# GroupNorm plus LoRA-merged 3x3 convolution with residual, as a row-wise Winograd F(4,3) kernel on split fp16, hand-synchronised across five engines

A Trainium2 kernel in raw Bass, reviewed for correctness before it was run.

## The reference

~~~python
import numpy as np
import jax
import jax.numpy as jnp
def _softmax(x, axis=-1):
    return jax.nn.softmax(x, axis=axis)
def _gelu(x):
    return jax.nn.gelu(x, approximate=True)
def _silu(x):
    return jax.nn.silu(x)
def _sigmoid(x):
    return jax.nn.sigmoid(x)
def _layernorm(x, axis=-1, eps=1e-5):
    m = jnp.mean(x, axis=axis, keepdims=True)
    v = jnp.var(x, axis=axis, keepdims=True)
    return (x - m) / jnp.sqrt(v + eps)
def _scatter_add(tgt, idx, src, axis=0):
    return tgt.at[idx].add(src)
def _segment_sum(src, seg, n):
    return jax.ops.segment_sum(src, seg, n)
kernel_name = 'mk_conv_preact_d1_conv_nchw256_4ff3ec'
def setup_inputs(seed: int = 0):
    np.random.seed(seed)
    _w = jnp.asarray
    def _rec_inputs():
        import jax
        import jax.numpy as jnp
        _gk = jax.random.key(seed)
        x = -0.0003972 + 0.9999 * jax.random.normal(jax.random.fold_in(_gk, 1), (8, 256, 80, 80), jnp.float32)
        return x
    x = _rec_inputs()
    def _L0_conv_setup():
        import jax, jax.numpy as jnp
        import numpy as np
        RANK = 8
        ALPHA = 16.0
        SCALING = ALPHA / RANK
        K = 3
        STRIDE = (1, 1)
        PAD = ((1, 1), (1, 1))
        IN_CH, OUT_CH = (256, 256)
        B, H, W = (8, 80, 80)
        def _conv(x, w):
            return jax.lax.conv_general_dilated(x, w, window_strides=STRIDE, padding=PAD, dimension_numbers=('NCHW', 'OIHW', 'NCHW'))
        key = jax.random.key(seed)
        k1, k2, k3, k4 = jax.random.split(key, 4)
        x = jax.random.normal(k1, (B, IN_CH, H, W), dtype=jnp.float32)
        W0 = jax.random.normal(k2, (OUT_CH, IN_CH, K, K), dtype=jnp.float32) * 0.02
        lora_A = jax.random.normal(k3, (RANK, IN_CH * K * K), dtype=jnp.float32) / np.sqrt(RANK)
        lora_B = jax.random.normal(k4, (OUT_CH, RANK), dtype=jnp.float32) * 0.02
        return {'x': x, 'W0': W0, 'lora_A': lora_A, 'lora_B': lora_B}
    _L0_conv_all = _L0_conv_setup()
    _L0_conv_in = {k: v for k, v in _L0_conv_all.items() if k in ('W0', 'lora_A', 'lora_B', )}
    del _L0_conv_all
    return {
        "x": x,
        "L0_conv_W0": _L0_conv_in["W0"],
        "L0_conv_lora_A": _L0_conv_in["lora_A"],
        "L0_conv_lora_B": _L0_conv_in["lora_B"],
    }
def reference(x, L0_conv_W0, L0_conv_lora_A, L0_conv_lora_B):
    import jax
    import jax.numpy as jnp
    def _L0_conv_ref(x, W0, lora_A, lora_B):
        import jax, jax.numpy as jnp
        import numpy as np
        RANK = 8
        ALPHA = 16.0
        SCALING = ALPHA / RANK
        K = 3
        STRIDE = (1, 1)
        PAD = ((1, 1), (1, 1))
        IN_CH, OUT_CH = (256, 256)
        B, H, W = (8, 80, 80)
        def _conv(x, w):
            return jax.lax.conv_general_dilated(x, w, window_strides=STRIDE, padding=PAD, dimension_numbers=('NCHW', 'OIHW', 'NCHW'))
        base_out = _conv(x, W0)
        in_ch = x.shape[1]
        A_kern = lora_A.reshape(RANK, in_ch, K, K)
        low = _conv(x, A_kern)
        delta = jnp.einsum('or,brhw->bohw', lora_B, low)
        return base_out + SCALING * delta
    def _gn(v, G=32, eps=1e-5):
        B_, C_, H_, W_ = v.shape
        g = v.reshape(B_, G, C_ // G, H_, W_)
        m = jnp.mean(g, axis=(2, 3, 4), keepdims=True)
        s = jnp.var(g, axis=(2, 3, 4), keepdims=True)
        return ((g - m) / jnp.sqrt(s + eps)).reshape(v.shape)
    def _ln_c(v, eps=1e-6):
        m = jnp.mean(v, axis=1, keepdims=True)
        s = jnp.var(v, axis=1, keepdims=True)
        return (v - m) / jnp.sqrt(s + eps)
    def _ln_t(v, eps=1e-5):
        m = jnp.mean(v, axis=-1, keepdims=True)
        s = jnp.var(v, axis=-1, keepdims=True)
        return (v - m) / jnp.sqrt(s + eps)
    def _to_tokens(v):
        B_, C_, H_, W_ = v.shape
        return v.reshape(B_, C_, H_ * W_).transpose(0, 2, 1)
    def _from_tokens(t, like):
        B_, C_, H_, W_ = like.shape
        return t.transpose(0, 2, 1).reshape(B_, C_, H_, W_)
    x = x + _L0_conv_ref(_gn(x), L0_conv_W0, L0_conv_lora_A, L0_conv_lora_B)
    return x
_drawn_inputs = setup_inputs
def setup_inputs(seed=0):
    import zlib
    import numpy as np
    out = dict(_drawn_inputs(seed))
    spreads = {}
    factors = {}
    for name, (base, spread) in spreads.items():
        noise = np.random.default_rng([zlib.crc32(name.encode()), seed]).standard_normal(out[name].shape)
        drawn = base * np.exp(spread * noise) if base else spread * noise
        out[name] = jnp.asarray(drawn.astype(out[name].dtype))
    for name, factor in factors.items():
        out[name] = (out[name] * factor).astype(out[name].dtype)
    return out
~~~

## The kernel

A first version; none has passed the check yet.

The kernel merges the LoRA update into the weights, then computes the 3x3 convolution as a vertical six-point transform with three horizontal taps. Weights and transformed inputs are each split into two fp16 parts, and three of the four products are accumulated in fp32 PSUM. Images stream as two half-planes through three SBUF slots. ScalarE gathers moments, centres, rounds and evacuates, while VectorE transforms, recombines and adds the result in place onto the centred input. Statistics for the next image run under the current one, and the group mean returns through the evacuation biases.

~~~python
from contextlib import ExitStack
import concourse.bass as bass
from concourse import mybir
ALU = mybir.AluOpType
ACT = mybir.ActivationFunctionType
AX_X = mybir.AxisListType.X
F32 = mybir.dt.float32
F16 = mybir.dt.float16
BF16 = mybir.dt.bfloat16
U32 = mybir.dt.uint32
P = 128
NB, CH, H, W = 8, 256, 80, 80
NC = CH // P
TAPS = 3
TILE_ROWS = 4
NJ = TILE_ROWS + TAPS - 1
HALF_ROWS = H // 2
HALF_TILES = HALF_ROWS // TILE_ROWS
SLOT_ROWS = HALF_ROWS + 2
BANK_TILES = 5
NG = HALF_TILES // BANK_TILES
BANK = BANK_TILES * W
PLANE = HALF_TILES * W
RANK = 8
LORA_SCALE = 2.0
GROUP = 8
EPS = 1e-5
PA, PB = 0.75, 1.5
A2, B2 = PA * PA, PB * PB
POINT_NORM = [A2 * B2] + [2 * A2 * (A2 - B2)] * 2 + [2 * B2 * (B2 - A2)] * 2 + [1.0]
PAIRS = [(1, 2), (3, 4), (0, 5)]
NP = len(PAIRS)
IMG_PAIRS = 2 * NP
U_SLOTS = 2
T_RING = 3
X_SCALE = 32.0
W_SCALE = 4096.0
W_ORDER = [(c, j) for pair in PAIRS for c in range(NC) for j in pair]
TRANSFORMED = 2 * 2 * NC
BASES = 2 * NC
ITEMS = 2 * NC
MIX = 20
FINALS = TILE_ROWS * NC
QUANTA = 4
MOMENTS = 3 * QUANTA
LINKS = 30
def build(nc, x, w0t, lora_at, lora_bt, out):
    x_v = x.rearrange("b (c p) h w -> b c p (h w)", p=P)
    out_v = out.rearrange("b (c p) h w -> b c p (h w)", p=P)
    with ExitStack() as ctx:
        def sb(name, shape, dt):
            return ctx.enter_context(nc.sbuf_tensor(name, shape, dt))
        def sem(name):
            return ctx.enter_context(nc.semaphore(name))
        xs = sb("xs", [P, 3, NC, SLOT_ROWS, W], F32)
        w_hi = sb("w_hi", [P, NC, NJ, TAPS, CH], F16)
        w_lo = sb("w_lo", [P, NC, NJ, TAPS, CH], F16)
        u = sb("u", [P, U_SLOTS, 2, 2, NC, HALF_TILES, W + 2], F16)
        work = sb("work", [P, 2 + T_RING, PLANE], F32)
        prod = sb("prod", [P, NC, 6, PLANE], F32)
        junk = sb("junk", [P, 2, HALF_ROWS // 2 * W], BF16)
        evac_scale = sb("evac_scale", [P, NJ], F32)
        w_ends = sb("w_ends", [P, 2], F32)
        w_ends_all = sb("w_ends_all", [P, 2], F32)
        w_max = sb("w_max", [P, 1], F32)
        w_power = sb("w_power", [P, 1], F32)
        w_inverse = sb("w_inverse", [P, 1], F32)
        w_scale = sb("w_scale", [P, 1], F32)
        sums = sb("sums", [P, NC, 2 * 2], F32)
        squares = sb("squares", [P, NC, 2 * 2], F32)
        neg_shift = sb("neg_shift", [P, NC], F32)
        neg_mean = sb("neg_mean", [P, NC], F32)
        var = sb("var", [P, NC], F32)
        std = sb("std", [P, NC], F32)
        small = sb("small", [P, 12, NC], F32)
        turn_in = sb("turn_in", [P, 32], F32)
        turned = sb("turned", [P, 32], F32)
        grouped = sb("grouped", [P, 4], F32)
        spread = sb("spread", [P, 32], F32)
        turn_out = sb("turn_out", [P, 32], F32)
        row_scale = sb("row_scale", [P, 2, NC], F32)
        bias = sb("bias", [P, 2, 4, NC], F32)
        ps = ctx.enter_context(nc.psum_tensor("ps", [P, 8, 512], F32))
        before = prod[:].rearrange("p c k n -> p (c k n)")
        w_end, a_end = NC * 9 * CH, (NC + 1) * 9 * CH
        w_full = before[:, 0:w_end].rearrange("p (c t n) -> p c t n", c=NC, t=9)
        lora_a = before[0:RANK, w_end:a_end].rearrange("r (t n) -> r t n", t=9)
        lora_b = before[0:RANK, a_end:a_end + CH]
        w_loaded = sem("w_loaded")
        lora_loaded = sem("lora_loaded")
        x_loaded = [[sem(f"x_loaded{s}{c}") for c in range(NC)] for s in range(3)]
        stored = [[sem(f"stored{s}{c}") for c in range(NC)] for s in range(3)]
        pads_zero = sem("pads_zero")
        turn_zero = sem("turn_zero")
        delta_ready = sem("delta_ready")
        merged = sem("merged")
        max_ready = sem("max_ready")
        max_all = sem("max_all")
        scale_step = sem("scale_step")
        scale_ready = sem("scale_ready")
        gbase_ready = sem("gbase_ready")
        g_ready = sem("g_ready")
        whi_ready = sem("whi_ready")
        wlo_ready = sem("wlo_ready")
        shift_sums = sem("shift_sums")
        shift_ready = sem("shift_ready")
        moments_ready = sem("moments_ready")
        stat_step = sem("stat_step")
        mean_ready = sem("mean_ready")
        var_ready = sem("var_ready")
        std_ready = sem("std_ready")
        norm_ready = sem("norm_ready")
        centred = sem("centred")
        base_ready = sem("base_ready")
        t_ready = sem("t_ready")
        hi_ready = sem("hi_ready")
        lo_ready = sem("lo_ready")
        pe_done = sem("pe_done")
        prod_ready = sem("prod_ready")
        mix_ready = sem("mix_ready")
        y_done = sem("y_done")
        def rows(slot, c, k):
            return xs[:, slot, c, k:k + TILE_ROWS * (HALF_TILES - 1) + 1:TILE_ROWS, :]
        def pair_no(i, s):
            return 2 * IMG_PAIRS * i + s
        def half_no(i, s):
            return 4 * i + s // NP
        def at_start(i, s, n):
            return isinstance(i, int) and pair_no(i, s) < n
        def slot_of(s):
            return 0 if s // NP % 2 == 0 else 1 + s // IMG_PAIRS % 2
        def plane(ap):
            return ap.rearrange("p (t w) -> p t w", w=W)
        def g_row(c, kh):
            return w_full[:, c, 3 * kh:3 * kh + 3, :].rearrange("p t n -> p (t n)")
        def g_tile(n):
            c, j = W_ORDER[n]
            if n >= TRANSFORMED:
                return g_row(c, 0 if j == 0 else TAPS - 1)
            return work[:, 1 + n % 4, 0:TAPS * CH]
        block = ctx.enter_context(nc.Block())
        @block.sync
        def _(sp):
            def load_top(b, c):
                sp.dma_start(xs[:, 0, c, 1:SLOT_ROWS, :].rearrange("p h w -> p (h w)"),
                             x_v[b, c, :, 0:(HALF_ROWS + 1) * W]).then_inc(x_loaded[0][c], 16)
            def load_bottom(b, par, c):
                sp.dma_start(xs[:, 1 + par, c, 0:SLOT_ROWS - 1, :].rearrange("p h w -> p (h w)"),
                             x_v[b, c, :, (HALF_ROWS - 1) * W:H * W]).then_inc(x_loaded[1 + par][c], 16)
            def store(b, slot, half, c):
                sp.dma_start(out_v[b, c, :, half * HALF_ROWS * W:(half + 1) * HALF_ROWS * W],
                             xs[:, slot, c, 1:HALF_ROWS + 1, :].rearrange("p h w -> p (h w)")
                             ).then_inc(stored[slot][c], 16)
            def images(i, last):
                for par in range(2):
                    b = 2 * i + par
                    more = not (last and par == 1)
                    if more:
                        for c in range(NC):
                            if not (isinstance(i, int) and i + par == 0):
                                sp.wait_ge(stored[2 - par][c], 16 * (i + par))
                            load_bottom(b + 1, 1 - par, c)
                    for c in range(NC):
                        sp.wait_ge(y_done, 2 * FINALS * b + FINALS - 2 + 2 * c)
                        store(b, 0, 0, c)
                    if more:
                        for c in range(NC):
                            sp.wait_ge(stored[0][c], 16 * (b + 1))
                        for c in reversed(range(NC)):
                            load_top(b + 1, c)
                    for c in range(NC):
                        sp.wait_ge(y_done, 2 * FINALS * b + 2 * FINALS - 2 + 2 * c)
                        store(b, 1 + par, 1, c)
            sp.dma_start(lora_a, lora_at).then_inc(lora_loaded, 16)
            sp.dma_start(lora_b, lora_bt).then_inc(lora_loaded, 16)
            sp.dma_start(w_full, w0t.rearrange("(c p) t n -> p c t n", p=P)).then_inc(w_loaded, 16)
            for c in range(NC):
                load_bottom(0, 0, c)
            for c in range(NC):
                load_top(0, c)
            images(0, False)
            with sp.Fori(1, NB // 2 - 1) as i:
                images(i, False)
            images(NB // 2 - 1, True)
            for c in range(NC):
                sp.wait_ge(stored[0][c], 16 * NB)
                for slot in (1, 2):
                    sp.wait_ge(stored[slot][c], 16 * (NB // 2))
        @block.gpsimd
        def _(pool):
            nc.gpsimd.memset(turn_in[:], 0.0).then_inc(turn_zero, 1)
            u_rows = u[:].rearrange("p s k l c t w -> p (s k l c t) w")
            nc.gpsimd.memset(u_rows[:, :, 0:1], 0.0).then_inc(pads_zero, 1)
            nc.gpsimd.memset(u_rows[:, :, W + 1:W + 2], 0.0).then_inc(pads_zero, 1)
            nc.gpsimd.memset(xs[:, 0, :, 0, :], 0.0).then_inc(pads_zero, 1)
            for slot in (1, 2):
                nc.gpsimd.memset(xs[:, slot, :, SLOT_ROWS - 1, :], 0.0).then_inc(pads_zero, 1)
            pool.wait_ge(max_ready, 2)
            nc.gpsimd.partition_all_reduce(w_ends_all[:], w_ends[:], P,
                                           bass.bass_isa.ReduceOp.absmax).then_inc(max_all, 1)
        @block.scalar
        def _(act):
            def unused(b, n):
                if n in (0, 1):
                    if not (isinstance(b, int) and b == 0):
                        act.wait_ge(moments_ready, MOMENTS * b - 1 + n)
                elif n < 6:
                    act.wait_ge(shift_sums, QUANTA * b + n - 1)
                else:
                    act.wait_ge(moments_ready, MOMENTS * b + n - 5)
                return junk[:, n % 2, :]
            def quarter(slot, c, p):
                return xs[:, slot, c, 1 + HALF_ROWS // 2 * p:1 + HALF_ROWS // 2 * (p + 1), :].rearrange(
                    "p h w -> p (h w)")
            def bottom_sum(b, par, loads, c, p):
                if p == 0:
                    act.wait_ge(x_loaded[1 + par][c], 16 * loads)
                nc.scalar.activation(unused(b, 2 * c + p), quarter(1 + par, c, p), ACT.Identity,
                                     accum_out=sums[:, c, p:p + 1]).then_inc(shift_sums, 1)
            def bottom_square(b, par, c, p):
                nc.scalar.activation(unused(b, 4 + 2 * c + p), quarter(1 + par, c, p), ACT.Square,
                                     bias=neg_shift[:, c:c + 1],
                                     accum_out=squares[:, c, p:p + 1]).then_inc(moments_ready, 1)
            def top_sum(b, c, p):
                if p == 0:
                    act.wait_ge(x_loaded[0][c], 16 * (b + 1))
                nc.scalar.activation(unused(b, 8 + 2 * c + p), quarter(0, c, p), ACT.Identity,
                                     accum_out=sums[:, c, 2 + p:3 + p]).then_inc(moments_ready, 1)
            def top_square(b, c, p):
                nc.scalar.activation(unused(b, 12 + 2 * c + p), quarter(0, c, p), ACT.Square,
                                     bias=neg_shift[:, c:c + 1],
                                     accum_out=squares[:, c, 2 + p:3 + p]).then_inc(moments_ready, 1)
            def centre(slot, c, p):
                r0 = (1 if slot == 0 else 0) + 21 * p
                part = xs[:, slot, c, r0:r0 + 21 - p, :]
                nc.scalar.activation(part, part, ACT.Identity, bias=neg_mean[:, c:c + 1]
                                     ).then_inc(centred, 1)
            def take_root(b):
                act.wait_ge(var_ready, b + 1)
                nc.scalar.activation(std[:], var[:], ACT.Sqrt).then_inc(std_ready, 1)
            def round_hi(i, s, n):
                c, k = n // 2, n % 2
                act.wait_ge(t_ready, ITEMS * pair_no(i, s) + n + 1)
                t = work[:, 2 + (ITEMS * s + n) % T_RING, :]
                nc.scalar.activation(u[:, s % U_SLOTS, k, 0, c, :, 1:W + 1], plane(t), ACT.Identity,
                                     scale=row_scale[:, s // IMG_PAIRS % 2, c:c + 1]).then_inc(hi_ready, 1)
            def evacuate(i, s, k):
                par, pair, j = s // IMG_PAIRS % 2, s % NP, PAIRS[s % NP][k]
                dest = {1: 0, 2: 1, 3: 3, 4: 4, 0: 3, 5: 5}[j]
                bias_at = {1: 0, 2: 1, 0: 2, 5: 3}.get(j)
                first = at_start(i, s, NP)
                half = half_no(i, s)
                for co in range(NC):
                    if co == 0:
                        if pair == 0 and not first:
                            act.wait_ge(mix_ready, MIX * half - (4 if k == 0 else 0))
                        if pair == 1 and k == 0 and not first:
                            act.wait_ge(y_done, FINALS * half)
                        if pair == 2:
                            act.wait_ge(y_done, FINALS * half + 2 + 2 * k)
                    act.wait_ge(pe_done, ITEMS * pair_no(i, s) + NC * k + co + 1)
                    src = ps[:, 4 * k + 2 * co:4 * k + 2 * co + 2, 0:BANK]
                    dst = prod[:, co, dest, :].rearrange("p (g n) -> p g n", g=NG)
                    if bias_at is None:
                        nc.scalar.activation(dst, src, ACT.Identity, scale=evac_scale[:, j:j + 1]
                                             ).then_inc(prod_ready, 1)
                    else:
                        nc.scalar.activation(dst, src, ACT.Identity, scale=evac_scale[:, j:j + 1],
                                             bias=bias[:, par, bias_at, co:co + 1]
                                             ).then_inc(prod_ready, 1)
            def step(i, s, rounds, stats):
                q, par = s % IMG_PAIRS, s // IMG_PAIRS % 2
                b = 2 * i + s // IMG_PAIRS
                quarters = [(c, p) for c in range(NC) for p in range(2)]
                extra = []
                if q == 0:
                    extra = [lambda c=c, p=p: centre(1 + par, c, p) for c, p in quarters]
                if stats and q == 1:
                    extra = [lambda c=c, p=p: bottom_sum(b + 1, 1 - par, i + 1 + par, c, p) for c, p in quarters]
                if stats and q == 3:
                    act.wait_ge(shift_ready, b + 2)
                    extra = [lambda c=c, p=p: bottom_square(b + 1, 1 - par, c, p) for c, p in quarters]
                if stats and q == 4:
                    extra = [lambda c=c, p=p: top_sum(b + 1, c, p) for c, p in quarters]
                    extra += [lambda c=c, p=p: top_square(b + 1, c, p) for c, p in quarters]
                if not at_start(i, s, 1):
                    evacuate(i, s - 1, 1)
                if stats and q == 5:
                    take_root(b + 1)
                    act.wait_ge(mean_ready, b + 2)
                    for c, p in quarters:
                        centre(0, c, p)
                    act.wait_ge(norm_ready, b + 2)
                for n in range(ITEMS):
                    if rounds:
                        round_hi(i, s + 1, n)
                    if extra:
                        extra.pop(0)()
                evacuate(i, s, 0)
                while extra:
                    extra.pop(0)()
            quarters = [(c, p) for c in range(NC) for p in range(2)]
            def round_w(n):
                c, j = W_ORDER[n]
                if n < TRANSFORMED:
                    act.wait_ge(g_ready, n + 1)
                nc.scalar.activation(w_hi[:, c, j, :, :].rearrange("p t n -> p (t n)"), g_tile(n),
                                     ACT.Identity, scale=w_scale[:]).then_inc(whi_ready, 1)
            for c, p in quarters:
                bottom_sum(0, 0, 1, c, p)
            act.wait_ge(shift_ready, 1)
            for c, p in quarters:
                bottom_square(0, 0, c, p)
            for c, p in quarters:
                top_sum(0, c, p)
            for c, p in quarters:
                top_square(0, c, p)
            act.wait_ge(scale_ready, 1)
            for n in range(len(W_ORDER)):
                round_w(n)
            take_root(0)
            act.wait_ge(mean_ready, 1)
            for c, p in quarters:
                centre(0, c, p)
            act.wait_ge(norm_ready, 1)
            for n in range(ITEMS):
                round_hi(0, 0, n)
            step(0, 0, True, True)
            with act.Fori(0, NB // 2 - 1) as i:
                for s in range(1, 13):
                    step(i, s, True, True)
            for s in range(1, 12):
                step(NB // 2 - 1, s, s < 11, s < IMG_PAIRS)
            evacuate(NB // 2 - 1, 2 * IMG_PAIRS - 1, 1)
        @block.vector
        def _(dve):
            linked = [0]
            def link(b, ins):
                linked[0] += 1
                ins.then_inc(stat_step, 1)
                dve.wait_ge(stat_step, LINKS * b + linked[0])
            def sm(n):
                return small[:, n, :]
            def shift(b):
                linked[0] = 0
                dve.wait_ge(shift_sums, QUANTA * (b + 1))
                link(b, nc.vector.tensor_tensor(sm(0), sums[:, :, 0], sums[:, :, 1], ALU.add))
                nc.vector.tensor_scalar(neg_shift[:], sm(0), -1.0 / (HALF_ROWS * W), None, ALU.mult
                                        ).then_inc(shift_ready, 1)
            def group_mean(b, src, dst):
                link(b, nc.vector.tensor_copy(turn_in[:, 0:NC], src))
                link(b, nc.vector.transpose(turned[:], turn_in[:]))
                link(b, nc.vector.tensor_reduce(grouped[:], turned[:].rearrange("p (g n) -> p g n", n=GROUP),
                                                AX_X, ALU.add))
                link(b, nc.vector.tensor_scalar(spread[:].rearrange("p (g n) -> p g n", n=GROUP),
                                                grouped[:, :, None].to_broadcast([P, 4, GROUP]),
                                                1.0 / GROUP, None, ALU.mult))
                link(b, nc.vector.transpose(turn_out[:], spread[:]))
                link(b, nc.vector.tensor_copy(dst, turn_out[:, 0:NC]))
            def statistics(b, par):
                dve.wait_ge(moments_ready, MOMENTS * (b + 1))
                link(b, nc.vector.tensor_reduce(sm(0), sums[:], AX_X, ALU.add))
                link(b, nc.vector.tensor_reduce(sm(1), squares[:], AX_X, ALU.add))
                link(b, nc.vector.tensor_scalar(sm(2), sm(0), 1.0 / (H * W), None, ALU.mult))
                link(b, nc.vector.tensor_tensor(sm(3), sm(2), neg_shift[:], ALU.add))
                link(b, nc.vector.tensor_tensor(sm(4), sm(3), sm(3), ALU.mult))
                link(b, nc.vector.scalar_tensor_tensor(out=sm(5), in0=sm(1), scalar=1.0 / (H * W), in1=sm(4),
                                                       op0=ALU.mult, op1=ALU.subtract))
                group_mean(b, sm(2), sm(6))
                nc.vector.tensor_scalar(neg_mean[:], sm(6), -1.0, None, ALU.mult).then_inc(mean_ready, 1)
                link(b, nc.vector.tensor_tensor(sm(7), sm(2), sm(6), ALU.subtract))
                link(b, nc.vector.tensor_tensor(sm(8), sm(7), sm(7), ALU.mult))
                link(b, nc.vector.tensor_tensor(sm(9), sm(8), sm(5), ALU.add))
                group_mean(b, sm(9), sm(10))
                nc.vector.tensor_scalar(var[:], sm(10), EPS, None, ALU.add).then_inc(var_ready, 1)
                for n, share in enumerate(((1 / A2 + 1 / PA) / 2, (1 / A2 - 1 / PA) / 2, 1 - 1 / A2, 1 - A2)):
                    link(b, nc.vector.tensor_scalar(bias[:, par, n, :], sm(6), share, None, ALU.mult))
                dve.wait_ge(std_ready, b + 1)
                link(b, nc.vector.reciprocal(sm(0), std[:]))
                link(b, nc.vector.tensor_tensor(sm(1), sm(0), sm(0), ALU.mult))
                link(b, nc.vector.tensor_tensor(sm(3), sm(1), var[:], ALU.mult))
                link(b, nc.vector.tensor_scalar(sm(4), sm(3), -0.5 * X_SCALE, 1.5 * X_SCALE, ALU.mult, ALU.add))
                nc.vector.tensor_tensor(row_scale[:, par, :], sm(0), sm(4), ALU.mult).then_inc(norm_ready, 1)
                assert linked[0] == LINKS, linked[0]
            def base(i, s, c):
                slot, pair = slot_of(s), s % NP
                if c == 0 and at_start(i, s, 1):
                    dve.wait_ge(pads_zero, 5)
                if pair == 0:
                    dve.wait_ge(centred, QUANTA * half_no(i, s) + 2 * c + 2)
                d = [rows(slot, c, k) for k in range(NJ)]
                near = -(A2 + B2)
                terms = [((d[2], -B2, d[4]), (d[1], -B2, d[3])),
                         ((d[2], -A2, d[4]), (d[1], -A2, d[3])),
                         ((d[2], near, d[4]), (d[3], near, d[5]))][pair]
                for n, (in0, scalar, in1) in enumerate(terms):
                    nc.vector.scalar_tensor_tensor(out=plane(work[:, n, :]), in0=in0, scalar=scalar, in1=in1,
                                                   op0=ALU.mult, op1=ALU.add).then_inc(base_ready, 1)
            def transform(i, s, c, k):
                slot, pair, n = slot_of(s), s % NP, 2 * c + k
                t = plane(work[:, 2 + (ITEMS * s + n) % T_RING, :])
                dve.wait_ge(base_ready, BASES * pair_no(i, s) + 2 * c + 2)
                if pair < 2:
                    p = (PA, PB)[pair] * (1 - 2 * k)
                    in0, scalar, in1 = plane(work[:, 1, :]), p, plane(work[:, 0, :])
                else:
                    in0, scalar, in1 = rows(slot, c, k), A2 * B2, plane(work[:, k, :])
                nc.vector.scalar_tensor_tensor(out=t, in0=in0, scalar=scalar, in1=in1,
                                               op0=ALU.mult, op1=ALU.add).then_inc(t_ready, 1)
            def round_lo(i, s, n):
                c, k = n // 2, n % 2
                t = plane(work[:, 2 + (ITEMS * s + n) % T_RING, :])
                dve.wait_ge(hi_ready, ITEMS * pair_no(i, s) + n + 1)
                nc.vector.scalar_tensor_tensor(out=u[:, s % U_SLOTS, k, 1, c, :, 1:W + 1], in0=t,
                                               scalar=row_scale[:, s // IMG_PAIRS % 2, c:c + 1],
                                               in1=u[:, s % U_SLOTS, k, 0, c, :, 1:W + 1],
                                               op0=ALU.mult, op1=ALU.subtract).then_inc(lo_ready, 1)
            def transform_pair(i, s):
                for c in range(NC):
                    base(i, s, c)
                    if c:
                        round_lo(i, s, 0)
                    transform(i, s, c, 0)
                    if c:
                        round_lo(i, s, 1)
                    transform(i, s, c, 1)
                round_lo(i, s, 2)
                round_lo(i, s, 3)
            def combine(i, s):
                slot, pair, half = slot_of(s), s % NP, half_no(i, s)
                M = [[prod[:, co, k, :] for k in range(6)] for co in range(NC)]
                def mixed(n):
                    dve.wait_ge(mix_ready, MIX * half + n)
                def stt(out, in0, scalar, in1):
                    return nc.vector.scalar_tensor_tensor(out=out, in0=in0, scalar=scalar, in1=in1,
                                                          op0=ALU.mult, op1=ALU.add)
                def finish(row, co, scalar, src):
                    y = rows(slot, co, 1 + row)
                    if scalar is None:
                        ins = nc.vector.tensor_tensor(y, plane(src), y, ALU.add)
                    else:
                        ins = stt(y, plane(src), scalar, y)
                    ins.then_inc(y_done, 1)
                for co in range(NC):
                    dve.wait_ge(prod_ready, ITEMS * pair_no(i, s) + NC + co + 1)
                    if pair == 0:
                        nc.vector.tensor_tensor(M[co][2], M[co][0], M[co][1], ALU.add).then_inc(mix_ready, 1)
                        nc.vector.tensor_tensor(M[co][1], M[co][0], M[co][1], ALU.subtract
                                                ).then_inc(mix_ready, 1)
                    elif pair == 1:
                        nc.vector.tensor_tensor(M[co][0], M[co][3], M[co][4], ALU.add).then_inc(mix_ready, 1)
                        nc.vector.tensor_tensor(M[co][4], M[co][3], M[co][4], ALU.subtract
                                                ).then_inc(mix_ready, 1)
                    else:
                        stt(M[co][1], M[co][4], (PB / PA) ** 3, M[co][1]).then_inc(mix_ready, 1)
                        nc.vector.tensor_tensor(M[co][2], M[co][0], M[co][2], ALU.add).then_inc(mix_ready, 1)
                if pair == 1:
                    for co in range(NC):
                        mixed(4 + 2 * co + 2)
                        stt(M[co][3], M[co][4], PB / PA, M[co][1]).then_inc(mix_ready, 1)
                    for co in range(NC):
                        stt(M[co][5], M[co][0], (PB / PA) ** 2, M[co][2]).then_inc(mix_ready, 1)
                    for co in range(NC):
                        mixed(9 + co)
                        finish(1, co, PA, M[co][3])
                    for co in range(NC):
                        mixed(11 + co)
                        finish(2, co, A2, M[co][5])
                if pair == 2:
                    for co in range(NC):
                        mixed(12 + 2 * co + 2)
                        nc.vector.tensor_tensor(M[co][3], M[co][2], M[co][3], ALU.add).then_inc(mix_ready, 1)
                        stt(M[co][5], M[co][1], PA ** 3, M[co][5]).then_inc(mix_ready, 1)
                    for co in range(NC):
                        mixed(16 + 2 * co + 2)
                        finish(0, co, None, M[co][3])
                        finish(3, co, None, M[co][5])
            def step(i, s, more, stats):
                q, par, b = s % IMG_PAIRS, s // IMG_PAIRS % 2, 2 * i + s // IMG_PAIRS
                if stats and q == 5:
                    statistics(b + 1, 1 - par)
                if not at_start(i, s, 1):
                    combine(i, s - 1)
                if stats and q == 2:
                    shift(b + 1)
                if more:
                    transform_pair(i, s + 1)
            dve.wait_ge(w_loaded, 16)
            for n in range(2 * 5):
                c, m = n // 5, n % 5
                dve.wait_ge(delta_ready, n + 1)
                part = w_full[:, c, 2 * m:min(2 * m + 2, 9), :].rearrange("p t n -> p (t n)")
                nc.vector.scalar_tensor_tensor(out=part, in0=ps[:, n % 8, 0:part.shape[1]], scalar=LORA_SCALE,
                                               in1=part, op0=ALU.mult, op1=ALU.add).then_inc(merged, 1)
            dve.wait_ge(merged, 10)
            for n, end in enumerate((ALU.max, ALU.min)):
                nc.vector.tensor_reduce(w_ends[:, n:n + 1], w_full.rearrange("p c t n -> p (c t n)"), AX_X, end
                                        ).then_inc(max_ready, 1)
            dve.wait_ge(max_all, 1)
            nc.vector.scalar_tensor_tensor(out=w_max[:], in0=w_ends_all[:, 0:1], scalar=1e-30,
                                           in1=w_ends_all[:, 1:2], op0=ALU.max, op1=ALU.max
                                           ).then_inc(scale_step, 1)
            dve.wait_ge(scale_step, 1)
            nc.vector.tensor_scalar(w_power[:].bitcast(U32), w_max[:].bitcast(U32), 0x7F800000, None,
                                    ALU.bitwise_and).then_inc(scale_step, 1)
            dve.wait_ge(scale_step, 2)
            nc.vector.reciprocal(w_inverse[:], w_power[:]).then_inc(scale_step, 1)
            for j in range(NJ):
                nc.vector.tensor_scalar(evac_scale[:, j:j + 1], w_power[:],
                                        1.0 / (W_SCALE * X_SCALE * POINT_NORM[j]), None, ALU.mult
                                        ).then_inc(scale_step, 1)
            dve.wait_ge(scale_step, 3)
            nc.vector.tensor_scalar(w_scale[:], w_inverse[:], W_SCALE, None, ALU.mult
                                    ).then_inc(scale_ready, 1)
            def lo_w(n):
                c, j = W_ORDER[n]
                dve.wait_ge(whi_ready, n + 1)
                hi = w_hi[:, c, j, :, :].rearrange("p t n -> p (t n)")
                nc.vector.scalar_tensor_tensor(out=w_lo[:, c, j, :, :].rearrange("p t n -> p (t n)"), in0=g_tile(n),
                                               scalar=w_scale[:], in1=hi, op0=ALU.mult,
                                               op1=ALU.subtract).then_inc(wlo_ready, 1)
            shift(0)
            dve.wait_ge(scale_ready, 1)
            for m in range(TRANSFORMED // 2):
                c, p = m % 2, (PA, PB)[m // 2]
                common = work[:, 0, 0:TAPS * CH]
                nc.vector.scalar_tensor_tensor(out=common, in0=g_row(c, 2), scalar=p * p, in1=g_row(c, 0),
                                               op0=ALU.mult, op1=ALU.add).then_inc(gbase_ready, 1)
                if m:
                    lo_w(2 * m - 2)
                    lo_w(2 * m - 1)
                dve.wait_ge(gbase_ready, m + 1)
                for k in range(2):
                    nc.vector.scalar_tensor_tensor(out=g_tile(2 * m + k), in0=g_row(c, 1),
                                                   scalar=p * (1 - 2 * k), in1=common,
                                                   op0=ALU.mult, op1=ALU.add).then_inc(g_ready, 1)
            for n in range(6, len(W_ORDER)):
                lo_w(n)
            statistics(0, 0)
            transform_pair(0, 0)
            step(0, 0, True, True)
            with dve.Fori(0, NB // 2 - 1) as i:
                for s in range(1, 13):
                    step(i, s, True, True)
            for s in range(1, 13):
                step(NB // 2 - 1, s, s < 11, s < IMG_PAIRS)
        @block.tensor
        def _(pe):
            pe.wait_ge(lora_loaded, 32)
            for n in range(10):
                c, m = n // 5, n % 5
                if n >= 8:
                    pe.wait_ge(merged, n - 7)
                for tap in range(2 * m, min(2 * m + 2, 9)):
                    mm = nc.tensor.matmul(ps[:, n % 8, (tap % 2) * CH:(tap % 2 + 1) * CH],
                                          lora_a[:, tap, c * P:(c + 1) * P], lora_b, start=True, stop=True)
                mm.then_inc(delta_ready, 1)
            pe.wait_ge(wlo_ready, NC * NJ)
            pe.wait_ge(pads_zero, 5)
            def multiply(Q, s):
                for k in range(2):
                    pe.wait_ge(lo_ready, ITEMS * Q + 3 + k)
                    for co in range(NC):
                        if not (isinstance(Q, int) and Q == 0):
                            pe.wait_ge(prod_ready, ITEMS * (Q - 1) + NC * k + co + 1)
                        terms = [(w, hl, ci, kw) for w, hl in ((w_hi, 0), (w_lo, 0), (w_hi, 1))
                                 for ci in range(NC) for kw in range(TAPS)]
                        for n, (w, hl, ci, kw) in enumerate(terms):
                            for g in range(NG):
                                mm = nc.tensor.matmul(
                                    plane(ps[:, 4 * k + 2 * co + g, 0:BANK]),
                                    w[:, ci, PAIRS[s % NP][k], kw, co * P:(co + 1) * P],
                                    u[:, s % U_SLOTS, k, hl, ci, g * BANK_TILES:(g + 1) * BANK_TILES, kw:kw + W],
                                    start=(n == 0), stop=(n == len(terms) - 1))
                        mm.then_inc(pe_done, 1)
            for s in range(IMG_PAIRS):
                multiply(s, s)
            with pe.Fori(1, NB) as b:
                for s in range(IMG_PAIRS):
                    multiply(IMG_PAIRS * b + s, s)
def kernel(x, L0_conv_W0, L0_conv_lora_A, L0_conv_lora_B):
    import numpy as np
    import concourse.bacc as bacc
    from concourse import mybir as mb
    from concourse.bass_utils import run_bass_kernel_spmd
    x = np.ascontiguousarray(x)
    w0t = np.ascontiguousarray(np.asarray(L0_conv_W0).transpose(1, 2, 3, 0).reshape(CH, 9, CH))
    lora_at = np.ascontiguousarray(np.asarray(L0_conv_lora_A).reshape(RANK, CH, 9).transpose(0, 2, 1))
    lora_bt = np.ascontiguousarray(np.asarray(L0_conv_lora_B).T)
    arrays = {"x_dram": x, "w0t_dram": w0t, "lora_at_dram": lora_at, "lora_bt_dram": lora_bt}
    nc = bacc.Bacc("TRN2", target_bir_lowering=False, num_devices=1)
    args = [nc.dram_tensor(name, a.shape, mb.dt.from_np(a.dtype), kind="ExternalInput").ap()
            for name, a in arrays.items()]
    out = nc.dram_tensor("out_dram", x.shape, mb.dt.from_np(x.dtype), kind="ExternalOutput").ap()
    build(nc, *args, out)
    r = run_bass_kernel_spmd(nc, [arrays], core_ids=[0])
    return r.results[0]["out_dram"]
~~~

## The check

The check is the build for the chip, then a run in the instruction-level simulator with its race detector on. The run must end, and the outputs must be finite and agree with the reference within bounds. The ways it can end:

A. it passes
B. a data race: two accesses to the same memory (SBUF, PSUM or DRAM) that nothing orders, a PSUM bank conflict among them
C. a semaphore race: a wait that different increments can meet, or an increment or clear that is not ordered with a wait and can change what the wait sees
D. deadlock or hang: instructions wait on each other for ever, whether the build finds the cycle, the simulator stops, or the run times out
E. NaN or inf turns up in an output or on the way
F. wrong values: finite, but they differ from the reference by more than the check allows
G. a read of memory that was never written or still holds another tile's data, or an access out of bounds
H. the build refuses the kernel: no space, an operand or instruction that the hardware rules do not allow, or a check of the builder such as low-precision accumulation
I. the chip stops the program with an error

## The review, before the run

**Mathematics.** With a=0.75 and b=1.5, `base` and `transform` give d4−b²d2 ± a(d3−b²d1) and its partners. `POINT_NORM` equals f′(p) at each finite point. `combine` rebuilds Σpᵏm, with m5 joining row 3. The bias shares sum to one mean for every output row: for row 3, a²+1−a². The halos are right: 41 rows are loaded, and the pad is row 0 (top) or row 41 (bottom).

**Space.** The large tensors take 80640+36864+26240+16000+38400+6400 = 204544 bytes per partition, and the small ones under 2 KB. The Trainium skill's SBUF page gives about 208 KiB usable, so this fits. `ps` is exactly eight banks.

**`prod`.**
- It first holds `w_full` and the LoRA factors. The first evacuation follows `pe.wait_ge(wlo_ready, NC * NJ)`, after every weight read.
- Each half makes 4+8+8 = 20 `mix_ready` increments.
- Plane 0 is last read at 16, which matches `MIX * half - 4`. Plane 1 is last read at 20.
- Plane 3 is reused after `y_done` 2 and plane 5 after 4. Pair 1 waits for `FINALS * half`.
- In the loop at i=0 these waits become ≥0, which is harmless.

**`u` and `work`.**
- `round_hi(s+1)` follows `evacuate(s-1, 1)`, so PE has finished with that `u` slot.
- Ring item m reuses the place of item m−3. `round_lo` of m−3 always precedes it, item 3 included, because `round_lo(0)` comes first.
- 48 mod 3 = 0, so the ring phase survives each loop trip.
- PE's `ITEMS * Q + 3 + k` covers lo items 0 and 2, then 1 and 3.

**PSUM.** Each (k, co) owns two banks. PE waits for `prod_ready` of the same (k, co) from the previous pair. Each bank's group opens with start on its first matmul. The delta matmuls share a bank on disjoint columns, each complete in itself, and reuse of banks 0 and 1 waits on `merged`.

**`xs` and DMA.** Stores wait for 6+2c of each half's eight `y_done`. Loads wait for `stored`. Slots 1 and 2 each take four stores and slot 0 takes eight, matching the final waits. `y` overwrites rows only after pair 2's transform of that half has been issued on VectorE.

**Statistics.** The links count 1+6+6+3+6+4+4 = 30. `neg_mean`, `neg_shift`, `var`, `std` and `sums` are each closed by a round trip between ScalarE and VectorE before rewriting. `bias` and `row_scale` alternate by image parity. The `junk` waits match the use two back: n=0 waits for 12b−1.

**Same-engine hazards.** VectorE read-after-write is always waited on, as the Trainium skill's VectorE page requires. Some write-after-read pairs carry no wait, such as `M[co][1]` being rewritten just after the sum reads it. Those rely on in-order execution.

**Deadlock.**
- At q=3, ScalarE waits for `shift_ready` before `evacuate(s-1, 1)`. VectorE issues that shift at q=2, after a combine needing only ScalarE's q=2 work.
- At q=5, `statistics` precedes `combine`. ScalarE evacuates q=4 and takes the root independently of that combine.
- `load_top` needs only VectorE's q=3 work. No cycle found.

**Semaphores.** Each counter has one producing engine or DMA stream. `lora_loaded` is waited on at its full 32.

**Numerics.** Scaled weights stay under 8192, or about 38900 after the b transform. Scaled inputs stay near 1000. Both fit fp16, and the dropped lo·lo term is about 2⁻²². `turn_in` is fully zeroed, so the transpose reads no unwritten bytes.

**Least trust.** `nc.gpsimd.memset(turn_in[:], 0.0).then_inc(turn_zero, 1)` has no waiter, yet `group_mean` writes and transposes `turn_in`. What orders them is indirect. The memset precedes `partition_all_reduce` in the same queue, and VectorE runs `dve.wait_ge(max_all, 1)` before `statistics(0, 0)`. By the Trainium skill's GPSIMD page, an instruction completes only when all eight cores are done, and each core takes instructions in order, so the ordering holds. `evac_scale` uses the same kind of argument through `scale_ready`. A detector that ignored in-order completion would report a race here. Builder risk remains in the loop-register waits and the partition reduction.

A 0.67, B 0.12, C 0.03, D 0.03, E 0.01, F 0.04, G 0.01, H 0.08, I 0.01

Forecast: A.

## The result

The version failed with a data race.

~~~text
RaceCondition: Single-core race (core 0)
WRITE(work) without proper synchronization with prior op READ(work) which is DVE instruction #27, but this WRITE is only synchronized with DVE instructions through #25.
Prior Instruction I-1257 : DVE TensorScalarPtr out=[dt.float32@work_set+1600:[[4000, 128], [1, 768]]] in=[dt.float32@prod_set+768:[[9600, 128], [1, 768]], -0.75, dt.float32@work_set:[[4000, 128], [1, 768]]] op0=AluOpType.mult reverse0=False op1=AluOpType.add reverse1=False apply_transpose=False is_tensor_scalar_addr=False is_scalar_tensor_tensor=True is_tensor_tensor_scan=False negate_second_output=False  update:S[g_ready]++1
Current Instruction I-1258 : DVE TensorScalarPtr out=[dt.float32@work_set:[[4000, 128], [1, 768]]] in=[dt.float32@prod_set+3840:[[9600, 128], [1, 768]], 0.5625, dt.float32@prod_set+2304:[[9600, 128], [1, 768]]] op0=AluOpType.mult reverse0=False op1=AluOpType.add reverse1=False apply_transpose=False is_tensor_scalar_addr=False is_scalar_tensor_tensor=True is_tensor_tensor_scan=False negate_second_output=False  update:S[gbase_ready]++1
~~~

## The repair

A later version passed the same check. Against the failing version:

~~~diff
--- before.py
+++ after.py
@@ -56,7 +56,8 @@
         w_hi = sb("w_hi", [P, NC, NJ, TAPS, CH], F16)
         w_lo = sb("w_lo", [P, NC, NJ, TAPS, CH], F16)
         u = sb("u", [P, U_SLOTS, 2, 2, NC, HALF_TILES, W + 2], F16)
-        work = sb("work", [P, 2 + T_RING, PLANE], F32)
+        common = sb("common", [P, NC, 2, PLANE], F32)
+        t_rows = sb("t_rows", [P, T_RING, PLANE], F32)
         prod = sb("prod", [P, NC, 6, PLANE], F32)
         junk = sb("junk", [P, 2, HALF_ROWS // 2 * W], BF16)
         evac_scale = sb("evac_scale", [P, NJ], F32)
@@ -137,7 +138,8 @@
             c, j = W_ORDER[n]
             if n >= TRANSFORMED:
                 return g_row(c, 0 if j == 0 else TAPS - 1)
-            return work[:, 1 + n % 4, 0:TAPS * CH]
+            tiles = (common[:, 1, 0, :], common[:, 1, 1, :], t_rows[:, 0, :], t_rows[:, 1, :])
+            return tiles[n % 4][:, 0:TAPS * CH]
         block = ctx.enter_context(nc.Block())
         @block.sync
         def _(sp):
@@ -241,7 +243,7 @@
             def round_hi(i, s, n):
                 c, k = n // 2, n % 2
                 act.wait_ge(t_ready, ITEMS * pair_no(i, s) + n + 1)
-                t = work[:, 2 + (ITEMS * s + n) % T_RING, :]
+                t = t_rows[:, (ITEMS * s + n) % T_RING, :]
                 nc.scalar.activation(u[:, s % U_SLOTS, k, 0, c, :, 1:W + 1], plane(t), ACT.Identity,
                                      scale=row_scale[:, s // IMG_PAIRS % 2, c:c + 1]).then_inc(hi_ready, 1)
             def evacuate(i, s, k):
@@ -386,30 +388,35 @@
                 slot, pair = slot_of(s), s % NP
                 if c == 0 and at_start(i, s, 1):
                     dve.wait_ge(pads_zero, 5)
+                    dve.wait_ge(wlo_ready, NC * NJ)
                 if pair == 0:
                     dve.wait_ge(centred, QUANTA * half_no(i, s) + 2 * c + 2)
+                if not at_start(i, s, 1):
+                    dve.wait_ge(t_ready, ITEMS * (pair_no(i, s) - 1) + 2 * c + 2)
                 d = [rows(slot, c, k) for k in range(NJ)]
                 near = -(A2 + B2)
                 terms = [((d[2], -B2, d[4]), (d[1], -B2, d[3])),
                          ((d[2], -A2, d[4]), (d[1], -A2, d[3])),
                          ((d[2], near, d[4]), (d[3], near, d[5]))][pair]
                 for n, (in0, scalar, in1) in enumerate(terms):
-                    nc.vector.scalar_tensor_tensor(out=plane(work[:, n, :]), in0=in0, scalar=scalar, in1=in1,
+                    nc.vector.scalar_tensor_tensor(out=plane(common[:, c, n, :]), in0=in0, scalar=scalar, in1=in1,
                                                    op0=ALU.mult, op1=ALU.add).then_inc(base_ready, 1)
             def transform(i, s, c, k):
                 slot, pair, n = slot_of(s), s % NP, 2 * c + k
-                t = plane(work[:, 2 + (ITEMS * s + n) % T_RING, :])
+                t = plane(t_rows[:, (ITEMS * s + n) % T_RING, :])
                 dve.wait_ge(base_ready, BASES * pair_no(i, s) + 2 * c + 2)
+                if not at_start(i, s, 1) or n >= T_RING:
+                    dve.wait_ge(lo_ready, ITEMS * pair_no(i, s) + n - T_RING + 1)
                 if pair < 2:
                     p = (PA, PB)[pair] * (1 - 2 * k)
-                    in0, scalar, in1 = plane(work[:, 1, :]), p, plane(work[:, 0, :])
+                    in0, scalar, in1 = plane(common[:, c, 1, :]), p, plane(common[:, c, 0, :])
                 else:
-                    in0, scalar, in1 = rows(slot, c, k), A2 * B2, plane(work[:, k, :])
+                    in0, scalar, in1 = rows(slot, c, k), A2 * B2, plane(common[:, c, k, :])
                 nc.vector.scalar_tensor_tensor(out=t, in0=in0, scalar=scalar, in1=in1,
                                                op0=ALU.mult, op1=ALU.add).then_inc(t_ready, 1)
             def round_lo(i, s, n):
                 c, k = n // 2, n % 2
-                t = plane(work[:, 2 + (ITEMS * s + n) % T_RING, :])
+                t = plane(t_rows[:, (ITEMS * s + n) % T_RING, :])
                 dve.wait_ge(hi_ready, ITEMS * pair_no(i, s) + n + 1)
                 nc.vector.scalar_tensor_tensor(out=u[:, s % U_SLOTS, k, 1, c, :, 1:W + 1], in0=t,
                                                scalar=row_scale[:, s // IMG_PAIRS % 2, c:c + 1],
@@ -418,12 +425,12 @@
             def transform_pair(i, s):
                 for c in range(NC):
                     base(i, s, c)
-                    if c:
-                        round_lo(i, s, 0)
-                    transform(i, s, c, 0)
-                    if c:
-                        round_lo(i, s, 1)
-                    transform(i, s, c, 1)
+                transform(i, s, 0, 0)
+                transform(i, s, 0, 1)
+                transform(i, s, 1, 0)
+                round_lo(i, s, 0)
+                round_lo(i, s, 1)
+                transform(i, s, 1, 1)
                 round_lo(i, s, 2)
                 round_lo(i, s, 3)
             def combine(i, s):
@@ -441,25 +448,31 @@
                     else:
                         ins = stt(y, plane(src), scalar, y)
                     ins.then_inc(y_done, 1)
-                for co in range(NC):
-                    dve.wait_ge(prod_ready, ITEMS * pair_no(i, s) + NC + co + 1)
-                    if pair == 0:
-                        nc.vector.tensor_tensor(M[co][2], M[co][0], M[co][1], ALU.add).then_inc(mix_ready, 1)
-                        nc.vector.tensor_tensor(M[co][1], M[co][0], M[co][1], ALU.subtract
-                                                ).then_inc(mix_ready, 1)
-                    elif pair == 1:
-                        nc.vector.tensor_tensor(M[co][0], M[co][3], M[co][4], ALU.add).then_inc(mix_ready, 1)
-                        nc.vector.tensor_tensor(M[co][4], M[co][3], M[co][4], ALU.subtract
-                                                ).then_inc(mix_ready, 1)
-                    else:
-                        stt(M[co][1], M[co][4], (PB / PA) ** 3, M[co][1]).then_inc(mix_ready, 1)
-                        nc.vector.tensor_tensor(M[co][2], M[co][0], M[co][2], ALU.add).then_inc(mix_ready, 1)
+                def both(out, k0, k1, op):
+                    for co in range(NC):
+                        nc.vector.tensor_tensor(M[co][out], M[co][k0], M[co][k1], op).then_inc(mix_ready, 1)
+                dve.wait_ge(prod_ready, ITEMS * (pair_no(i, s) + 1))
+                if pair == 0:
+                    if not at_start(i, s, NP):
+                        mixed(0)
+                    both(2, 0, 1, ALU.add)
+                    for co in range(NC):
+                        mixed(1 + co)
+                        nc.vector.tensor_tensor(M[co][1], M[co][0], M[co][1], ALU.subtract).then_inc(mix_ready, 1)
                 if pair == 1:
-                    for co in range(NC):
-                        mixed(4 + 2 * co + 2)
+                    mixed(4)
+                    both(0, 3, 4, ALU.add)
+                    for co in range(NC):
+                        mixed(5 + co)
+                        nc.vector.tensor_tensor(M[co][4], M[co][3], M[co][4], ALU.subtract).then_inc(mix_ready, 1)
+                    for co in range(NC):
+                        mixed(7 + co)
                         stt(M[co][3], M[co][4], PB / PA, M[co][1]).then_inc(mix_ready, 1)
+                    if not at_start(i, s, NP):
+                        dve.wait_ge(y_done, FINALS * half)
                     for co in range(NC):
                         stt(M[co][5], M[co][0], (PB / PA) ** 2, M[co][2]).then_inc(mix_ready, 1)
+                    dve.wait_ge(t_ready, ITEMS * NP * (half + 1))
                     for co in range(NC):
                         mixed(9 + co)
                         finish(1, co, PA, M[co][3])
@@ -467,13 +480,18 @@
                         mixed(11 + co)
                         finish(2, co, A2, M[co][5])
                 if pair == 2:
-                    for co in range(NC):
-                        mixed(12 + 2 * co + 2)
+                    mixed(12)
+                    for co in range(NC):
+                        stt(M[co][1], M[co][4], (PB / PA) ** 3, M[co][1]).then_inc(mix_ready, 1)
+                    both(2, 0, 2, ALU.add)
+                    for co in range(NC):
+                        mixed(15 + co)
                         nc.vector.tensor_tensor(M[co][3], M[co][2], M[co][3], ALU.add).then_inc(mix_ready, 1)
                         stt(M[co][5], M[co][1], PA ** 3, M[co][5]).then_inc(mix_ready, 1)
                     for co in range(NC):
-                        mixed(16 + 2 * co + 2)
+                        mixed(17 + 2 * co)
                         finish(0, co, None, M[co][3])
+                        mixed(18 + 2 * co)
                         finish(3, co, None, M[co][5])
             def step(i, s, more, stats):
                 q, par, b = s % IMG_PAIRS, s // IMG_PAIRS % 2, 2 * i + s // IMG_PAIRS
@@ -523,16 +541,20 @@
             dve.wait_ge(scale_ready, 1)
             for m in range(TRANSFORMED // 2):
                 c, p = m % 2, (PA, PB)[m // 2]
-                common = work[:, 0, 0:TAPS * CH]
-                nc.vector.scalar_tensor_tensor(out=common, in0=g_row(c, 2), scalar=p * p, in1=g_row(c, 0),
+                even = common[:, 0, m % 2, 0:TAPS * CH]
+                if m >= 2:
+                    dve.wait_ge(g_ready, 2 * m - 2)
+                nc.vector.scalar_tensor_tensor(out=even, in0=g_row(c, 2), scalar=p * p, in1=g_row(c, 0),
                                                op0=ALU.mult, op1=ALU.add).then_inc(gbase_ready, 1)
                 if m:
                     lo_w(2 * m - 2)
                     lo_w(2 * m - 1)
                 dve.wait_ge(gbase_ready, m + 1)
                 for k in range(2):
+                    if m >= 2:
+                        dve.wait_ge(wlo_ready, 2 * m + k - 3)
                     nc.vector.scalar_tensor_tensor(out=g_tile(2 * m + k), in0=g_row(c, 1),
-                                                   scalar=p * (1 - 2 * k), in1=common,
+                                                   scalar=p * (1 - 2 * k), in1=even,
                                                    op0=ALU.mult, op1=ALU.add).then_inc(g_ready, 1)
             for n in range(6, len(W_ORDER)):
                 lo_w(n)
~~~

## Which parts matter

Each of these was run through the same check:

- only the part of the repair at lines 444 to 471 (from `for co in range(NC):`) of the failing version: failed with a data race, as before
- the repair without its part at lines 444 to 471 (from `for co in range(NC):`) of the failing version: passed the check

## Why

The race is a write-after-read on one scratch plane between two VectorE instructions. It lies in the loop that builds the transformed weights:

`common = work[:, 0, 0:TAPS * CH]`

Every trip m writes this plane, and both tiles of that trip read it as `in1=common`. The only wait on the loop's own products is `dve.wait_ge(gbase_ready, m + 1)`. It orders the plane's write before the tiles' reads. Nothing orders the tiles' reads before the next trip's write.

The message can be counted out.
- The prior instruction has scalar -0.75, reads `prod_set+768` (`g_row(0, 1)`) and writes `work_set+1600`, which is plane 2. That is `g_tile(1)`: m=0, k=1.
- The current instruction has scalar 0.5625 and reads offset 3840, which is 2304 + 1536, `g_row(1, 2)`. That is the plane's write at m=1.
- Before the loop VectorE issues ten merges, two reductions, `w_max`, `w_power`, `w_inverse`, six `evac_scale`, `w_scale` and two in `shift(0)`: 24 instructions.
- The plane's write at m=0 is therefore #25, and the tiles are #26 and #27. The wait for `gbase_ready` 1 covers "through #25". The next write follows #27 with no wait between.

At m=1 `lo_w(0)` and `lo_w(1)` would have supplied an order, since `lo_w(1)` waits for `whi_ready` 2 and ScalarE's `round_w(1)` waits for `g_ready` 2. They stand after the write.

In the repair, two changes remove this pair and its repeats on later trips. `even = common[:, 0, m % 2, 0:TAPS * CH]` sends trip 1 to another plane. `dve.wait_ge(g_ready, 2 * m - 2)` for m ≥ 2 makes each reuse wait for the two tiles that read the plane two trips back. That is a real order, not a way round the checker.

By the code, the same fault stands in two more places of the failing version.
- In `transform_pair`, `base(i, s, 1)` rewrites `work` planes 0 and 1 straight after `transform(i, s, 0, 1)` reads from them. The `centred` wait at pair 0 concerns ScalarE and does not cover that transform.
- `transform` of item 3 rewrites the ring place that `round_lo` of item 0 has read. The waits between them cover neither that read nor anything later on VectorE.

The repair answers these with a plane pair per channel block (`common[:, c, n, :]`), a new order of calls, and the `t_ready` and `lo_ready` waits. That the checker would have stopped there next is not run.

The runs of parts settle the rewrite in `combine` (lines 444 to 471). Alone it leaves the data race. The repair without it passes. So that rewrite has nothing to do with this failure.

Some waits in the rest repeat an order that already holds by the code. `wlo_ready, 2 * m + k - 3` covers reads that the old `gbase_ready` wait already followed.

The evidence leaves two things open. No run isolates the weight loop from the `base`/`transform` changes. Nor does any run show why the checker accepted the unwaited pair in `combine`, where `M[co][1]` is read by the sum and rewritten at once by the difference. There the writer also reads the bytes it writes, but that this is the reason is not run.

A smaller repair for the reported pair alone is one wait for `g_ready` at 2m before the plane's write when m > 0. Not run.

## On a chip

No harm on a chip is shown. The VectorE page that the review cites measures a read-after-write without a semaphore as unsafe and gives no such measurement for a write-after-read. It draws the next operation as held until the pipe is empty, which is after the last input is consumed, although it adds that an operation which is not held starts earlier. So an overwritten plane is neither shown nor fully excluded, and only the checker is known to object.

## The review in hindsight

The review met the right class and let it go: "Some write-after-read pairs carry no wait, such as `M[co][1]` being rewritten just after the sum reads it. Those rely on in-order execution." It let program order on one engine stand in place of a wait, and it gave B 0.12.

Its one example was a pair that the checker accepts, since the repair without the `combine` part passed.

The `u` and `work` section reasoned the same way. It closed the ring with "`round_lo` of m−3 always precedes it", which is program order and not a wait. It never listed `common = work[:, 0, 0:TAPS * CH]`, a single plane written on each of four trips.

Asking which wait covers the `g_tile(1)` read before the m=1 write would have found only `gbase_ready`, which counts the plane's writes and not its reads.

The place it trusted least, `turn_in`, was unchanged in the version that passed.

## What to carry to other kernels

In hand-synchronised code, ask of every scratch buffer that a loop rewrites which wait covers its last read, even when reader and writer share one in-order engine. The checker here refused a VectorE write after a VectorE read with no wait between them.
A wait for the producer's increment orders that write before the reads after it, and by itself says nothing of when those reads are done. For reuse, look for a wait on the readers' counter, on a later compute instruction of their engine, or on something that has itself waited for the readers, placed before the rewrite.
When a review notes unwaited pairs of a class, list all of them instead of excusing one: here the example named was accepted and another was refused.
